# A change to a kernel

A Trainium2 kernel in raw Bass. Each change is traced through the code before it is run; then its result is given, and at the end why.

## The inputs

The reference program's inputs, by name, type and shape:

~~~text
x: float32 [1250, 512]
src: int32 [41250]
dst: int32 [41250]
L0_gnn_W1_l: float32 [512, 512]
L0_gnn_b1: float32 [512]
L0_gnn_W1_r: float32 [512, 512]
L0_gnn_W2_l: float32 [512, 512]
L0_gnn_b2: float32 [512]
L0_gnn_W2_r: float32 [512, 512]
L0_ffn_router_w1: float32 [128, 512]
L0_ffn_router_b1: float32 [128]
L0_ffn_router_w2: float32 [8, 128]
L0_ffn_router_b2: float32 [8]
L0_ffn_norm_s_w: float32 [512]
L0_ffn_norm_s_b: float32 [512]
L0_ffn_norm_t_w: float32 [512]
L0_ffn_norm_t_b: float32 [512]
L0_ffn_sp_in_w: float32 [4, 1536, 512]
L0_ffn_sp_in_b: float32 [4, 1536]
L0_ffn_sp_out_w: float32 [4, 512, 512]
L0_ffn_sp_out_b: float32 [4, 512]
L0_ffn_tq_w: float32 [4, 512, 512]
L0_ffn_tq_b: float32 [4, 512]
L0_ffn_tk_w: float32 [4, 512, 512]
L0_ffn_tk_b: float32 [4, 512]
L0_ffn_tv_w: float32 [4, 512, 512]
L0_ffn_tv_b: float32 [4, 512]
L0_ffn_tp_w: float32 [4, 512, 512]
L0_ffn_tp_b: float32 [4, 512]
L0_ffn_cross_in_w: float32 [1536, 512]
L0_ffn_cross_in_b: float32 [1536]
L0_ffn_cross_out_w: float32 [512, 512]
L0_ffn_cross_out_b: float32 [512]
L0_ffn_norm_mlp_w: float32 [512]
L0_ffn_norm_mlp_b: float32 [512]
L0_ffn_mlp_w1: float32 [2048, 512]
L0_ffn_mlp_b1: float32 [2048]
L0_ffn_mlp_w2: float32 [512, 2048]
L0_ffn_mlp_b2: float32 [512]
~~~

## The kernel

This version passes the check below. Parts that the changes do not touch are left out, as marked.

~~~python
from collections import namedtuple
from contextlib import ExitStack
import concourse.bass as bass
from concourse import mybir
F32 = mybir.dt.float32
F32R = mybir.dt.float32r
BF16 = mybir.dt.bfloat16
I32 = mybir.dt.int32
ALU = mybir.AluOpType
ACT = mybir.ActivationFunctionType
AX = mybir.AxisListType
ds = bass.ds
T, D, H, HD, NEXP = 1250, 512, 8, 64, 4
P = 125
NT = T // P
KC = D // 128
# ... lines 17 to 29 left out
CHUNKS = [(0, 512), (512, 512), (1024, 226)]
# ... lines 31 to 36 left out
ORDER = ["g1l", "g1r", "g2l", "g2r", "qs", "ks", "vs", "us", "qc", "qt", "kt", "vt", "ut", "kc", "vc", "uc"]
UNIT = {n: 4 * i for i, n in enumerate(ORDER)}
# ... lines 39 to 51 left out
class Chain:
    def __init__(self, eng, sem, base=0):
        self.eng, self.sem, self.base, self.n = eng, sem, base, 0
    def __call__(self, ins):
        self.n += 1
        ins.then_inc(self.sem, 1)
        self.eng.wait_ge(self.sem, self.base + self.n)
class Attn:
    def __init__(self, turn, causal):
        self.turn, self.causal = turn, causal
        self.S = NT // 2 if causal else NT
        self.N = H * self.S
        self.per = 2 * self.S
# ... lines 65 to 68 left out
        self.runs = [self.runs_of(k) for k in range(self.S)]
        self.cum = [sum(len(r) for r in self.runs[:k]) for k in range(self.S + 1)]
# ... lines 71 to 80 left out
    def parts(self, n):
        k = n % self.S
# ... lines 83 to 90 left out
    def runs_of(self, k):
        found = []
        for bank, (j0, count) in enumerate(self.spans):
            for part, (_, _, blocks, first) in enumerate(self.parts(k)):
                lo, hi = max(j0, first), min(j0 + count, first + blocks)
                if lo < hi:
                    found.append((bank, part, lo, hi))
# ... lines 98 to 102 left out
    def run(self, n, bank):
        upto = sum(1 for r in self.runs[n % self.S] if r[0] <= bank)
        return self.runs0 + n // self.S * self.cum[-1] + self.cum[n % self.S] + upto
    def group(self, m):
        return self.groups0 + m + 1
    def group_of(self, n):
        h, k = divmod(n, self.S)
        return 3 * h + k // 2 if self.causal else n // 2
    def pairs_of(self, m):
# ... lines 112 to 115 left out
        if second is not None:
            found.append((second, 252 * (2 * first + 2), 2 * second + 2))
        return found
    def chunks(self, m):
        found = []
        for at, (pair, offset, count) in enumerate(self.pairs_of(m)):
# ... lines 122 to 125 left out
    def gathered(self, n):
        if not self.causal:
            return (n - 3) // 2 if n >= 3 and n % 2 else None
        h, k = divmod(n, self.S)
# ... lines 130 to 132 left out
    def broadcast(self, n):
# ... lines 134 to 136 left out
        for j, (k, head, g) in enumerate(((18, 2, 2), (20, 3, 0), (23, 3, 2))):
# ... lines 138 to 149 left out
def gnn_ffn_program(nc, x, src, dst, weights, qkv_bias, out_bias, row_bias, ln_cols, mlp_b1,
                    router_w1, router_w2, router_b1, router_b2, out):
    with ExitStack() as ctx:
        def sb(name, shape, dt=F32):
            return ctx.enter_context(nc.sbuf_tensor(name, shape, dt))
        def sem(name):
            return ctx.enter_context(nc.semaphore(name))
        F = sb("F", [128, 22872])
        R = sb("R", [128, 22740], F32R)
        w_raw = sb("w_raw", [128, 2, 512])
        w_hi = sb("w_hi", [128, 4, 512], F32R)
        w_lo = sb("w_lo", [128, 4, 512], F32R)
# ... lines 162 to 183 left out
        def flat(a):
            return ps[:, 3 * a:3 * a + 3, :].rearrange("p a b -> p (a b)")
        def rows(a):
            return a.rearrange("p (i f) -> p i f", i=NT)
        def cols(a):
            return a.rearrange("p (k t) -> p k t", k=KC)
        AT = F[:, 0:NT * TA].rearrange("p (h d) -> p h d", h=NT)
        RW = rows(F[:, 12700:17820])
        ZT = cols(F[:, 17872:22872])
# ... lines 193 to 224 left out
        QK = F[:, 0:10000].rearrange("p (j m t) -> p j m t", j=2, m=KC)
        V = rows(F[:, 10000:15120])
        XR = cols(F[:, 10000:15000])
        PW = F[:, 15120:17872].rearrange("p (b t) -> p b t", b=2)
        PB = PW[:, :, 0:T]
        ACC = rows(F[:, 0:5120])
        XL = rows(F[:, 4880:10000])
        YL = V
# ... lines 233 to 239 left out
        X0 = (cols(R[:, 0:5000]), cols(R[:, 5000:10000]))
        X1 = (cols(R[:, 10000:15000]), cols(R[:, 15000:20000]))
# ... lines 242 to 250 left out
        K_CUTS = [slice(lo, min(lo + 314, T)) for lo in range(0, T, 314)]
# ... lines 252 to 254 left out
        def spread_views(K):
            whole = [t[0:P, 2:4, :].rearrange("p s (i d) -> p (s i) d", d=128) for t in (w_hi, w_lo)]
            if K.causal:
                rest = [t[0:P, 1, 0:256].rearrange("p (i d) -> p i d", d=128) for t in (w_hi, w_lo)]
# ... lines 259 to 264 left out
        def probs_run(K, n, p, part, lo, hi):
            m, (i, _, _, first) = K.group_of(n), K.parts(n)[part]
# ... lines 267 to 271 left out
        zt_d = nc.dram_tensor("zt_d", [128, KC, T], F32, kind="Internal").ap()
        xt_d = nc.dram_tensor("xt_d", [128, KC, T], F32, kind="Internal").ap()
        qc_d = nc.dram_tensor("qc_d", [128, KC, T], F32, kind="Internal").ap()
# ... lines 275 to 277 left out
        const_ok, small_in, w_split, w_used = (sem(n) for n in ("const_ok", "small_in", "w_split", "w_used"))
        w_in = [sem("w_in0"), sem("w_in1")]
        ln_names = "src0 src1 var std nrm tr ev lk"
        ln0, ln2, ln3 = (Sems(sem, n, ln_names) for n in ("lnx", "lnz", "lnm"))
        y_norm, y_ready = sem("y_norm"), sem("y_ready")
        x_in = [sem(f"x_in{i}") for i in range(3)]
        ln1 = Sems(sem, "h", "nrm tr ev lk")
        sp = {n: Sems(sem, "cut_" + n, names) for n, names in
              dict(x="hi lo", h="hi lo", s="val hi lo", os="hi lo", t="val hi lo st0 st1", ot="hi lo", oc="hi lo",
                   m="hi lo").items()}
        pj = {n: Sems(sem, "prod_" + n, names) for n, names in
              dict(g="ps a v", qk="a", v="ps v", u="a v t", uc="ps v", m1="a v t", m2="ps a v").items()}
        A = Sems(sem, "att", "qin0 qin1 cut scores negmax exp tr hi lo pv inv ihi ilo bc bot post norm lk")
        KS_, KT_, KC_ = Attn(0, False), Attn(1, True), Attn(2, False)
        KT_.after(KS_)
        KC_.after(KT_)
        ag = [Sems(sem, f"agg{n}", "hi lo pe cnt dv") for n in range(2)]
        e = Sems(sem, "edge", "in_ lk tr mm mmd mmi base flags ev")
        key_ready, lo_sq, lo_ready, oh_used, at_zero, at_added = (
            sem(n) for n in ("key_ready", "lo_sq", "lo_ready", "oh_used", "at_zero", "at_added"))
        far = Sems(sem, "far", "lk ready used added")
        at_done = sem("at_done")
        r = Sems(sem, "router", "in_ sums row tr col h he l i lk")
        bcol_in = [sem(f"bcol_in{i}") for i in range(4)]
        ocol_in = [sem(f"ocol_in{i}") for i in range(2)]
# ... lines 303 to 309 stand in the diff
            value = rinv.rearrange("p (b i) -> p i b", b=2)[:, i0:i1, :].unsqueeze(3).to_broadcast([P, i1 - i0, 2, HD])
            return hi, lo, value
        block = ctx.enter_context(nc.Block())
        @block.sync
        def _(eng):
            def load_units(unit, count, dram):
                for j in range(count):
                    if not isinstance(unit, int) or unit + j >= 2:
                        eng.wait_ge(w_split, 2 * (unit + j) - 2)
                    eng.dma_start(w_raw[:, j % 2, :], weights[ds(dram + j, 1), :, :].rearrange("a p c -> p (a c)")
                                  ).then_inc(w_in[j % 2], 16)
            def load_row(n, row):
# ... lines 322 to 330 left out
            def load_heads(K):
                for hp in range(H // 2):
                    for b in range(2):
                        if hp:
                            eng.wait_ge(A.scores, K.super((2 * hp + b - 1) * K.S - 1))
# ... lines 336 to 342 left out
            for n, (lo, hi) in enumerate(X_LOADS):
# ... lines 344 to 373 left out
            eng.dma_start(zt_d, ZT).then_inc(zt_st, 16)
            load_units(UNIT["ks"], 8, e_s * 16 + (S0 + 4))
            eng.wait_ge(pj["qk"].a, 8)
            eng.wait_ge(zt_st, 16)
            load_heads(KS_)
            load_units(UNIT["us"], 4, e_s * 16 + (S0 + 12))
            load_units(UNIT["qc"], 4, C0)
            eng.dma_start(bcol[:], qkv_bias[2 * NEXP, :, :]).then_inc(bcol_in[1], 16)
            load_row(3, e_t + ROWB["vt"])
            eng.wait_ge(sp["os"].lo, KC)
            eng.wait_ge(zt_st, 16)
            eng.dma_start(ZT, zt_d).then_inc(zt_in, 16)
            eng.wait_ge(pj["u"].v, 4)
# ... lines 387 to 400 stand in the diff
            load_units(UNIT["ut"], 4, e_t * 16 + (T0 + 12))
            eng.wait_ge(A.cut, 26 * H)
            eng.wait_ge(sp["t"].st0, 32)
            eng.wait_ge(sp["t"].st1, 32)
            eng.dma_start(XR, xt_d).then_inc(xr_in, 16)
            eng.dma_start(bcol[:], qkv_bias[2 * NEXP, :, :]).then_inc(bcol_in[3], 16)
            load_row(4, ROWB["vc"])
            eng.wait_ge(qc_st, 16 * 4)
            eng.dma_start(QK[:, 0, :, :], qc_d).then_inc(qc_in, 16)
            load_units(UNIT["kc"], 8, C0 + 4)
            eng.wait_ge(pj["qk"].a, 24)
# ... lines 412 to 415 left out
            eng.dma_start(XL[0:P], x1_d.rearrange("i p f -> p i f")).then_inc(ln3.src0, 16)
# ... lines 417 to 421 left out
            for i in range(NT):
                eng.wait_ge(fin, i + 1)
                eng.dma_start(out[i, :, :], ACC[0:P, i, :]).then_inc(out_st, 16)
            eng.wait_ge(out_st, 16 * NT)
        @block.gpsimd
        def _(eng):
# ... lines 428 to 443 left out
            def hi_part(to, a):
                return eng.tensor_tensor(to, a, zero[0:to.shape[0], :].to_broadcast(list(to.shape)), ALU.add)
            def cut_unit(u, s):
# ... lines 447 to 455 left out
                hi_part(w_hi[:, s, :], w_raw[:, s % 2, :]).then_inc(w_split, 1)
                eng.wait_ge(w_split, 2 * u + 1)
                eng.tensor_tensor(w_lo[:, s, :], w_raw[:, s % 2, :], w_hi[:, s, :].bitcast(F32), ALU.subtract
                                  ).then_inc(w_split, 1)
            def cut_units(unit, end):
                for u in range(unit, end):
                    cut_unit(u, u % 4)
            def spread(K, hp):
# ... lines 464 to 467 left out
                for part in range(2):
                    hi, lo, value = inverse_part(K, part)
                    eng.tensor_tensor(hi, value, zero[0:P, :].unsqueeze(2).unsqueeze(3).to_broadcast(list(hi.shape)),
                                      ALU.add).then_inc(A.ihi, 1)
                    eng.wait_ge(A.ihi, 2 * q + part + 1)
                    eng.tensor_tensor(lo, value, hi.bitcast(F32), ALU.subtract).then_inc(A.ilo, 1)
            def unit_r():
                eng.wait_ge(x1_st, 16 * NT)
                hi_part(ident_r[:, 0:P], ident[0:P, 0:P]).then_inc(unit_ok, 1)
                eng.tensor_tensor(ident_r[:, P:P + 1], zero[0:P, :], zero[0:P, :], ALU.add).then_inc(unit_ok, 1)
# ... lines 478 to 484 left out
            def residual_rows():
# ... lines 486 to 488 left out
                for i in range(NT):
                    y = YL[0:P, i, :]
                    eng.tensor_scalar(y, XL[0:P, i, :], mr1[0:P, i, 0:1], mr1[0:P, i, 1:2], ALU.subtract, ALU.mult
                                      ).then_inc(y_norm, 1)
                    eng.wait_ge(y_norm, i + 1)
                    eng.tensor_tensor(y, y, brow[0:P, :], ALU.add).then_inc(y_ready, 1)
# ... lines 495 to 498 left out
            def cut_heads(K):
                for hp in range(H // 2):
                    for b in range(2):
# ... lines 502 to 507 left out
                        for part, sl in enumerate(K_CUTS):
                            keys, top_ = KS[b][64:128, sl], KT[64:128, 0:sl.stop - sl.start]
                            eng.tensor_tensor(top_, keys.bitcast(F32), zero[64:128, :].to_broadcast(list(top_.shape)),
                                              ALU.add).then_inc(A.cut, 1)
                            eng.wait_ge(A.cut, n0 + 2 + 2 * part)
                            eng.tensor_tensor(keys, keys.bitcast(F32), top_.bitcast(F32), ALU.subtract
                                              ).then_inc(A.cut, 1)
                            eng.wait_ge(A.cut, n0 + 3 + 2 * part)
# ... lines 516 to 518 left out
                        eng.tensor_tensor(QSL[b], QSL[b].bitcast(F32), QSH[b].bitcast(F32), ALU.subtract
# ... lines 520 to 529 left out
                        eng.tensor_tensor(VS[b][:, :, 64:128], vh, VS[b][:, :, 0:64].bitcast(F32), ALU.subtract
                                          ).then_inc(A.cut, 1)
                    if hp:
                        if hp == 1:
                            eng.wait_ge(w_used, UNIT[("us", "ut", "uc")[K.turn]])
                        spread(K, hp - 1)
                u = UNIT[("us", "ut", "uc")[K.turn]]
# ... lines 537 to 544 left out
            cut_units(4, UNIT["us"])
            unit_r()
            cut_heads(KS_)
            cut_units(UNIT["us"] + ahead(KS_), UNIT["ut"])
# ... lines 549 to 552 left out
            for i in range(NT):
                tk = slice(P * i, P * i + P)
                eng.wait_ge(ln3.ev, i + 3)
                eng.tensor_tensor(X0[0][:, :, tk], ZT[:, :, tk], zero[:, :].unsqueeze(2).to_broadcast([128, KC, P]),
                                  ALU.add).then_inc(sp["m"].hi, 1)
# ... lines 558 to 561 left out
        def _(eng):
            def three(to, ah, al, bh, bl, first, last):
                eng.matmul(to, ah, bh, start=first, stop=False)
                eng.matmul(to, al, bh, start=False, stop=False)
                return eng.matmul(to, ah, bl, start=False, stop=last)
            def turn(L, b, i, source=None):
                eng.wait_ge(L.nrm, i + 1)
                eng.wait_ge(L.ev, i + 1)
                t = 2 if L is ln2 else b
                for k in range(KC):
                    a = TB[0:P, t, 128 * k:128 * k + 128] if source is None else source[:, 128 * k:128 * k + 128]
                    ins = eng.transpose(ps[:, 6 + b, P * k:P * k + P], a, ident[0:P, 0:P])
                ins.then_inc(L.tr, 1)
            def product_cols(J, unit, X, free, n0=0, k_ready=None, k0=0, last=None, rows=None):
                for m in range(4):
                    eng.wait_ge(w_split, 2 * (unit + m) + 2)
                    if not isinstance(n0, int) or n0 + m >= 2:
                        eng.wait_ge(free, n0 + m - 1)
                    if rows is not None and m < 2:
# ... lines 581 to 593 stand in the diff
                    eng.wait_ge(free, n0 + i - 1)
                tk = slice(P * i, P * i + P)
                if i == 0:
                    eng.wait_ge(w_split, 2 * (unit + k) + 2)
                    if ready is not None:
                        eng.wait_ge(ready, k0 + k + 1)
                ins = three(ps[0:P, 6 + i % 2, :], X[0][:, k, tk], X[1][:, k, tk],
                            w_hi[:, k, :], w_lo[:, k, :], k == 0, k == KC - 1)
                if i == NT - 1 and k < KC - 1:
                    ins.then_inc(w_used, 1)
                if k == KC - 1:
                    ins.then_inc(J.ps, 1)
                    if i == NT - 1:
                        eng.wait_ge(J.ps, n0 + NT)
                        eng.sem_inc(w_used, 1)
            def product_tile(J, i, unit, X, free, n0=0, ready=None, k0=0):
                for k in range(KC):
                    product_part(J, i, k, unit, X, free, n0, ready, k0)
            def product_rows(J, unit, X, free, n0=0, ready=None, k0=0, again=False, evicted=None):
                for lo, hi in BLOCKS:
                    for k in range(KC):
                        if lo == 0:
                            eng.wait_ge(w_split, 2 * (unit + k) + 2)
                            if ready is not None:
                                eng.wait_ge(ready, k0 + k + 1)
                        for i in range(lo, hi):
                            tk = slice(P * i, P * i + P)
# ... lines 621 to 624 left out
                            if k == 0 and i in (2, 5) and evicted is not None:
                                eng.wait_ge(evicted[0], evicted[1] - (1 if i == 2 else 0))
                            ins = three(ps[0:P, bank_of(i), :], X[0][:, k, tk], X[1][:, k, tk],
                                        w_hi[:, k, :], w_lo[:, k, :], k == 0, k == KC - 1)
                            if k == KC - 1:
                                ins.then_inc(J.ps, 1)
                        if hi == NT and k < KC - 1:
                            ins.then_inc(w_used, 1)
                eng.wait_ge(J.ps, n0 + NT)
# ... lines 634 to 695 left out
            def scores(K, n):
                h, k = divmod(n, K.S)
# ... lines 698 to 701 left out
                for i, first, blocks, _ in K.parts(n):
# ... lines 703 to 707 left out
                    while at < end:
# ... lines 709 to 715 left out
                        piece = flat(n % 2)[0:P, at:to]
# ... lines 717 to 719 left out
                        if diagonal:
                            d = max(at, d0)
                            col = d - d0 + 1 - odd
                            ins = eng.matmul(flat(n % 2)[0:P, d:to], ident_r[:, 0:P], mask_r[:, col:col + to - d],
# ... lines 724 to 726 left out
            def turn_probs(K, n):
                eng.wait_ge(A.exp, K.super(n))
                for bank, (j0, count) in enumerate(K.spans):
# ... lines 730 to 733 left out
            def values(K, m, lo, hi):
                h = m // K.G
                if lo == 0:
                    last = 2 * m + 1 if not K.causal else h * K.S + min(2 * (m % 3) + 1, K.S - 1)
# ... lines 738 to 740 left out
                    if K.held_by(m) is not None:
# ... lines 742 to 751 left out
            def spread_inverses(K, pair, j, bank):
                q = K.pairs0 + pair
                eng.wait_ge(A.ilo, 2 * q + (2 if j == 2 else 1))
                if K.turn == 0 and pair == 0 and j == 0:
                    eng.wait_ge(unit_ok, 2)
                for t, i in enumerate(range(4 * j, min(NT, 4 * j + 4))):
# ... lines 758 to 762 left out
            def attend(K):
                if K.causal:
                    eng.wait_ge(unit_ok, 1)
                    eng.wait_ge(mask_ok, 3)
                scores(K, 0)
                for n in range(K.N + 2):
                    h, k = divmod(n, K.S)
# ... lines 770 to 784 left out
                    if K.broadcast(n) is not None:
# ... lines 786 to 801 left out
            for g in range(NG):
                group(g)
                i, k = g // KC, g % KC
                if i < NT:
                    product_part(pj["g"], i, k, UNIT["g1l"], X0, pj["g"].v, ready=sp["x"].lo)
                elif i < 2 * NT:
                    product_part(pj["g"], i - NT, k, UNIT["g1r"], X0, pj["g"].v, n0=NT)
# ... lines 809 to 812 left out
            product_rows(pj["g"], UNIT["g2l"], X0, pj["g"].v, n0=2 * NT, ready=sp["h"].lo)
            product_rows(pj["g"], UNIT["g2r"], X0, pj["g"].v, n0=3 * NT, again=True)
# ... lines 815 to 820 left out
            for k in range(KC):
                ins = eng.matmul(ps[:, 5, k:k + 1], prow[:, 128 * k:128 * k + 128], ones[0:1, 0:1], start=True, stop=True)
            ins.then_inc(r.tr, 1)
            eng.wait_ge(r.in_, 32)
            eng.wait_ge(r.col, 1)
            for k in range(KC):
                ins = eng.matmul(ps[:, 5, 8:9], w1r[:, 128 * k:128 * k + 128], rt[:, 1 + k:2 + k],
                                 start=(k == 0), stop=(k == KC - 1))
            ins.then_inc(r.h, 1)
            eng.wait_ge(r.he, 1)
            eng.matmul(ps[0:1, 5, 16:24], rt[:, 5:6], w2r, start=True, stop=True).then_inc(r.l, 1)
            product_cols(pj["qk"], UNIT["qs"], X0, pj["qk"].a, n0=0, k_ready=sp["s"].lo)
            product_cols(pj["qk"], UNIT["ks"], X0, pj["qk"].a, n0=4)
# ... lines 834 to 841 stand in the diff
            product_rows(pj["v"], UNIT["vt"], X0, pj["v"].v, n0=1 * NT, evicted=(pj["qk"].a, 20))
            eng.wait_ge(pj["v"].v, 1 * NT + 8)
            attend(KT_)
            product_cols(pj["u"], UNIT["ut"], X1, pj["u"].v, n0=4, k_ready=sp["ot"].lo)
            product_cols(pj["qk"], UNIT["kc"], X0, pj["qk"].a, n0=20, k_ready=pj["u"].t, k0=4,
                         last=(pj["u"].v, 8))
            product_rows(pj["v"], UNIT["vc"], X0, pj["v"].v, n0=2 * NT, evicted=(pj["qk"].a, 24))
            eng.wait_ge(pj["v"].v, 2 * NT + 8)
            attend(KC_)
            for i in range(NT + 2):
                if i < NT:
                    product_tile(pj["uc"], i, UNIT["uc"], X1, pj["uc"].v, ready=sp["oc"].lo)
                if i >= 2:
# ... lines 855 to 857 left out
                    for k in range(KC):
# ... lines 859 to 861 left out
            def mlp(q):
                u = 8 * q + UNIT["mlp"]
                if isinstance(q, int):
                    eng.wait_ge(sp["m"].lo, NT)
                product_cols(pj["m1"], u, X0, pj["m1"].a, n0=4 * q,
                             rows=None if isinstance(q, int) else (pj["m2"].v, NT * q - 5, NT * q - 2))
                product_rows(pj["m2"], u + 4, X1, pj["m2"].v, n0=NT * q, ready=pj["m1"].t, k0=4 * q,
# ... lines 869 to 873 left out
        def _(eng):
# ... lines 875 to 878 left out
            def cols_out(L, b, i, func=ACT.Copy):
                eng.wait_ge(L.tr, i + 3)
                eng.activation(ZT[:, :, ds(i * P, P)],
                               ps[:, 6 + b, 0:KC * P].rearrange("p (k t) -> p k t", k=KC), func).then_inc(L.ev, 1)
            def cut_hi(S, get, X, affine):
                for k in range(KC):
                    if affine:
                        eng.wait_ge(S.val, k + 1)
                    eng.activation(X[0][:, k, :], get(k), ACT.Copy).then_inc(S.hi, 1)
            def bias_cols(J, unit, dst_, bias, scale, n0=0):
                for m in range(4):
                    eng.wait_ge(w_used, unit + m + 1)
                    eng.activation(dst_[:, m, :], flat(m % 2)[:, 0:T], ACT.Identity, bias=bias[:, m:m + 1],
                                   scale=scale).then_inc(J.a, 1)
            def attend(K):
                def exponentials(n):
# ... lines 895 to 897 left out
                    h = n // K.S
                    for part, (i, at, blocks, first) in enumerate(K.parts(n)):
                        u = NT * (h % 2) + i
                        ins = eng.activation(PW[0:P, n % 2, P * first:P * first + P * blocks],
                                             flat(n % 2)[0:P, at:at + P * blocks], ACT.Exp,
                                             bias=ngm[0:P, 2 * (n % 2) + part:2 * (n % 2) + part + 1],
                                             accum_out=rsum[:, h // 2 % 2, u:u + 1])
                    ins.then_inc(A.exp, 1)
                def probs_hi(n):
# ... lines 907 to 909 left out
                    for bank, part, lo, hi in K.runs[n % K.S]:
                        j0 = K.spans[bank][0]
                        eng.wait_ge(A.tr, K.bank(n, bank))
                        eng.activation(probs_run(K, n, 0, part, lo, hi),
                                       ps[0:P, 3 * (n % 2) + bank, P * (lo - j0):P * (hi - j0)]
                                       .rearrange("p (c t) -> p c t", c=hi - lo), ACT.Copy).then_inc(A.hi, 1)
                def bottom(m):
# ... lines 917 to 920 left out
                    eng.activation(comb[m % 2][:, 0:w], ps[64:128, pair_bank(m), 0:w], ACT.Copy).then_inc(A.bot, 1)
                exponentials(0)
                for n in range(K.N + 2):
# ... lines 924 to 927 left out
                    if K.gathered(n) is not None:
                        bottom(K.gathered(n))
                    if n == K.ends:
# ... lines 931 to 933 left out
                        for part in range(2):
                            hi, _, value = inverse_part(K, part)
                            eng.activation(hi, value, ACT.Copy).then_inc(A.ihi, 1)
            eng.wait_ge(e.tr, 1)
            for bank, t in ((4, loT), (5, keyT)):
                eng.activation(t[:, 0:EC].rearrange("p (q j) -> p j q", j=EJ),
                               ps[0:P, bank, 0:EC].rearrange("p (j q) -> p j q", j=EJ), ACT.Copy).then_inc(e.ev, 1)
# ... lines 941 to 946 left out
            cut_hi(sp["x"], lambda k: ZT[:, k, :], X0, False)
            def rows_hi(J, n0, first_i=0, end_i=NT, at=bank_of):
                for i in range(first_i, end_i):
                    eng.wait_ge(J.ps, n0 + i + 1)
                    eng.activation(Y[0][0:P, i, :], ps[0:P, at(i), :], ACT.Copy).then_inc(J.a, 1)
            def aggregate(layer):
                A, L = ag[layer], (ln1, ln2)[layer]
                def stage(i):
                    for h in range(2):
                        eng.wait_ge(A.pe, 2 * i + h + 1)
                        eng.activation(AS[0][h], AT[0:P, 5 * h:5 * h + 5, ds(i * P, P)], ACT.Copy).then_inc(A.hi, 1)
                def finish(i, b):
                    cols_out(L, b, i, ACT.Copy if layer else ACT.Relu)
# ... lines 960 to 991 left out
            eng.wait_ge(sp["x"].lo, KC)
            squares(0)
            for g in range(NG):
# ... lines 995 to 997 left out
                i = (g - KC - 1) // KC
                if g % KC == 1 and 0 <= i < NT:
# ... lines 1000 to 1004 left out
            cut_hi(sp["h"], lambda k: ZT[:, k, :], X0, False)
            rows_hi(pj["g"], 2 * NT)
            aggregate(1)
            eng.wait_ge(r.tr, 1)
            eng.wait_ge(x1_st, 16 * NT)
            eng.activation(prow, ps[0:1, 4, :], ACT.Copy, scale=1.0 / T).then_inc(r.row, 1)
            eng.wait_ge(r.tr, 2)
            eng.activation(rt[:, 1:5], ps[:, 5, 0:4], ACT.Copy).then_inc(r.col, 1)
            eng.wait_ge(small_in, 64)
            eng.wait_ge(r.h, 1)
            eng.activation(rt[:, 5:6], ps[:, 5, 8:9], ACT.Gelu, bias=rt[:, 0:1]).then_inc(r.he, 1)
            cut_hi(sp["s"], lambda k: PB[:, k % 2, :], X0, True)
            eng.wait_ge(biasq, 1)
# ... lines 1018 to 1035 stand in the diff
            bias_cols(pj["qk"], UNIT["kt"], QK[:, 1], bcol[:, 4:8], 1.0)
            attend(KT_)
            cut_out(sp["ot"], KT_)
            out_hi(pj["u"], 4)
            eng.wait_ge(bcol_in[3], 16)
            bias_cols(pj["qk"], UNIT["kc"], QK[:, 1], bcol[:, 4:8], 1.0)
            attend(KC_)
            cut_out(sp["oc"], KC_)
            for i in range(NT + 2):
                if i < NT:
                    eng.wait_ge(ln3.var, i + 1)
                    eng.activation(sd[0:P, i % 2, 0:1], mv[0:P, i % 2, 1:2], ACT.Sqrt, bias=eps_t[0:P, :]
                                   ).then_inc(ln3.std, 1)
                if i >= 2:
                    j = i - 2
                    eng.wait_ge(ln3.tr, j + 3)
                    for k in range(KC):
                        ins = eng.activation(ZT[:, k, P * j:P * j + P], ps[:, 4 + j % 2, P * k:P * k + P],
                                             ACT.Identity, bias=lncol[:, 5, k:k + 1], scale=lncol[:, 4, k:k + 1])
                    ins.then_inc(ln3.ev, 1)
            def mlp(q):
                for m in range(4):
# ... lines 1058 to 1061 left out
                    eng.activation(PB[:, m % 2, :], flat(m % 2)[:, 0:T], ACT.Gelu, bias=b1).then_inc(pj["m1"].a, 1)
# ... lines 1063 to 1066 left out
        def _(eng):
# ... lines 1068 to 1077 left out
            for j in range(2, NT):
                link(eng.scalar_tensor_tensor(out=h_f, in0=s_f, scalar=float(P * j), in1=h_f, op0=ALU.is_ge, op1=ALU.add))
            link(eng.scalar_tensor_tensor(out=l_f, in0=h_f, scalar=float(P), in1=s_f, op0=ALU.mult, op1=ALU.subtract))
            eng.scalar_tensor_tensor(out=k_f, in0=d_f, scalar=float(NT), in1=h_f, op0=ALU.mult, op1=ALU.add
                                     ).then_inc(e.mm, 1)
            d3 = d_f.rearrange("q (j p) -> q j p", j=EJ)
            link(eng.tensor_reduce(out=mm2[:, 0:3], in_=d3, op=ALU.min, axis=AX.X))
            eng.tensor_reduce(out=mm2[:, 3:6], in_=d3, op=ALU.max, axis=AX.X).then_inc(e.mm, 1)
# ... lines 1086 to 1091 left out
            for i in range(NT + 1):
                if i < NT:
                    for n, (lo, hi) in enumerate(X_LOADS):
# ... lines 1095 to 1097 left out
                if i:
# ... lines 1099 to 1101 left out
                    eng.tensor_scalar(XA[0:P, i - 1, :], XA[0:P, i - 1, :], mv[0:P, b, 0:1], sd[0:P, b, 1:2],
                                      ALU.subtract, ALU.mult).then_inc(ln0.nrm, 1)
# ... lines 1104 to 1107 left out
            link(eng.tensor_reduce(out=lowest, in_=four[:, 0, :, :], op=ALU.min, axis=AX.X))
            link(eng.tensor_reduce(out=highest, in_=four[:, 1, :, :], op=ALU.max, axis=AX.X))
            link(eng.tensor_scalar(ten, lowest, float(NT), None, ALU.mult))
            key4 = keyT.rearrange("p (g c) -> p g c", c=EG)
            link(eng.tensor_tensor(key4, key4, ten.unsqueeze(2).to_broadcast([P, NG, EG]), ALU.subtract))
# ... lines 1113 to 1117 left out
            link(eng.tensor_tensor(spans, highest[0:1, :], lowest[0:1, :], ALU.subtract))
            link(eng.tensor_reduce(out=top[:, 1:2], in_=spans, op=ALU.max, axis=AX.X))
            link(eng.tensor_tensor(above, highest[0:1, 0:NG - 8], lowest[0:1, 8:NG], ALU.is_ge))
            link(eng.tensor_reduce(out=top[:, 0:1], in_=above, op=ALU.max, axis=AX.X))
            eng.tensor_scalar(flags[:, 0:1], top[:, 0:1], 1.0, None, ALU.mult).then_inc(e.flags, 1)
            eng.tensor_scalar(flags[:, 1:2], top[:, 1:2], 1.0, None, ALU.mult).then_inc(e.flags, 1)
            def cut_lo(S, get, X):
                for k in range(KC):
                    eng.wait_ge(S.hi, k + 1)
                    eng.tensor_tensor(X[1][:, k, :], get(k), X[0][:, k, :].bitcast(F32), ALU.subtract).then_inc(S.lo, 1)
            def cut_affine(S, w, b, X, stored=False):
                for k in range(KC):
                    if k >= 2 and stored:
                        eng.wait_ge((S.st0, S.st1)[k % 2], 16)
                    if k >= 2:
                        eng.wait_ge(S.lo, k - 1)
                    eng.tensor_scalar(PB[:, k % 2, :], ZT[:, k, :], lncol[:, w, k:k + 1], lncol[:, b, k:k + 1],
                                      ALU.mult, ALU.add).then_inc(S.val, 1)
                    if k:
                        lo_affine(S, X, k - 1)
                lo_affine(S, X, KC - 1)
            def lo_affine(S, X, k):
                eng.wait_ge(S.hi, k + 1)
                eng.tensor_tensor(X[1][:, k, :], PB[:, k % 2, :], X[0][:, k, :].bitcast(F32), ALU.subtract
                                  ).then_inc(S.lo, 1)
            eng.wait_ge(ln0.ev, NT + 2)
            cut_lo(sp["x"], lambda k: ZT[:, k, :], X0)
            def rows_lo(J, a0, first_i=0, end_i=NT, at=bank_of):
                for i in range(first_i, end_i):
                    eng.wait_ge(J.a, a0 + i + 1)
                    eng.tensor_tensor(Y[1][0:P, i, :], ps[0:P, at(i), :], Y[0][0:P, i, :].bitcast(F32), ALU.subtract
                                      ).then_inc(J.v, 1)
            def row_bias(J, dst_, n0, i, at=bank_of):
                eng.wait_ge(J.ps, n0 + i + 1)
                eng.tensor_tensor(dst_[0:P, i, :], ps[0:P, at(i), :], brow[0:P, :], ALU.add).then_inc(J.v, 1)
            def rows_bias(J, dst_, n0, row):
                eng.wait_ge(row_in, 16 * row)
                for i in range(NT):
                    row_bias(J, dst_, n0, i)
                eng.wait_ge(J.v, n0 + NT)
                eng.sem_inc(row_free, 1)
            def aggregate(layer, nlo):
                A, L = ag[layer], (ln1, ln2)[layer]
                def stage_lo(i):
                    with eng.If(nlo > 0):
                        for h in range(2):
                            eng.wait_ge(A.hi, 2 * i + h + 1)
                            eng.tensor_tensor(AS[1][h], AT[0:P, 5 * h:5 * h + 5, ds(i * P, P)], AS[0][h].bitcast(F32),
                                              ALU.subtract).then_inc(A.lo, 1)
                def finish(i, b):
# ... lines 1168 to 1171 left out
                    if layer == 0:
# ... lines 1173 to 1175 left out
                        eng.scalar_tensor_tensor(out=TB[0:P, b, :], in0=ps[0:P, b, :], scalar=rc, in1=rw,
                                                 op0=ALU.mult, op1=ALU.add).then_inc(L.nrm, 1)
# ... lines 1178 to 1180 left out
                    c(eng.scalar_tensor_tensor(out=rw, in0=ps[0:P, b, :], scalar=rc, in1=rw, op0=ALU.mult, op1=ALU.add))
                    eng.sem_inc(A.dv, 1)
                    eng.wait_ge((L.src0, L.src1)[b], (i - b) * 8 + 16)
                    c(eng.tensor_tensor(rw, rw, TB[0:P, b, :], ALU.add))
# ... lines 1185 to 1190 left out
                    eng.tensor_scalar(TB[0:P, b, :], rw, mv[0:P, b, 0:1], sd[0:P, b, 1:2],
                                      ALU.subtract, ALU.mult).then_inc(ysum, 1)
# ... lines 1193 to 1198 left out
                    eng.tensor_scalar(TB[0:P, 2, :], TB[0:P, b, :], mv[0:P, b, 0:1], sd[0:P, b, 1:2],
                                      ALU.subtract, ALU.mult).then_inc(L.nrm, 1)
# ... lines 1201 to 1220 left out
            def add_group(g):
# ... lines 1222 to 1226 left out
                eng.tensor_tensor(to, ps[0:P, g % 4, 0:WK].rearrange("p (d h) -> p h d", h=NT), to, ALU.add
                                  ).then_inc(at_added, 1)
            def far_groups(extra):
# ... lines 1230 to 1232 left out
                with eng.If(extra > 0):
                    with eng.Fori(0, extra):
                        n = eng.snap(links)
                        eng.tensor_scalar(keyT, keyT, float(WK), None, ALU.subtract).then_inc(far.lk, 1)
                        eng.wait_ge(far.lk, n + 1)
                        eng.tensor_scalar(lowest, lowest, float(WD), float(T), ALU.add, ALU.min).then_inc(far.lk, 1)
# ... lines 1239 to 1242 left out
                        with eng.Fori(0, NG) as g:
                            now = eng.snap(done)
                            d0 = eng.value_load(first_d[0:1, ds(g, 1)], min_val=0, max_val=T)
                            for c in range(EG):
                                eng.tensor_scalar(oh_lo[:, 0, c, :], iota_b[:, 0:128], loT[:, ds(g * EG + c, 1)], 0.0,
                                                  ALU.add, ALU.is_equal)
# ... lines 1249 to 1253 left out
                            eng.tensor_tensor(to, ps[0:P, 0, 0:WK].rearrange("p (d h) -> p h d", h=NT), to, ALU.add
# ... lines 1255 to 1259 left out
            eng.wait_ge(sp["x"].lo, KC)
            eng.wait_ge(at_zero, 2)
            for g in range(NG + LAG):
# ... lines 1263 to 1266 left out
                i = (g - KC - 1) // KC
                if g % KC == 2 and 0 <= i < NT:
                    rows_lo(pj["g"], 0, i, i + 1, pair_bank)
                elif g % KC == 2 and NT <= i < 2 * NT:
# ... lines 1271 to 1281 left out
            cut_lo(sp["h"], lambda k: ZT[:, k, :], X0)
# ... lines 1283 to 1287 left out
            link(eng.tensor_tensor(rt[0:1, 24:32], ps[0:1, 5, 16:24], rt[0:1, 8:16], ALU.add))
            for j in range(2):
                lg = rt[0:1, 24 + 4 * j:28 + 4 * j]
                link(eng.tensor_reduce(out=rt[0:1, 32:33], in_=lg, op=ALU.max, axis=AX.X))
                link(eng.scalar_tensor_tensor(out=rt[0:1, 36:40], in0=lg, scalar=rt[0:1, 32:33], in1=rt[0:1, 16:20],
                                              op0=ALU.is_equal, op1=ALU.mult))
                link(eng.tensor_reduce(out=rt[0:1, 33:34], in_=rt[0:1, 36:40], op=ALU.max, axis=AX.X))
                eng.tensor_scalar(idx_i[0:1, j:j + 1], rt[0:1, 33:34], -1.0, 4.0, ALU.mult, ALU.add).then_inc(r.i, 1)
# ... lines 1296 to 1298 left out
            def attend(K):
                def greatest(n):
                    eng.wait_ge(A.scores, K.super(n))
                    for part, (_, at, blocks, _) in enumerate(K.parts(n)):
                        ins = eng.tensor_reduce(out=ngm[0:P, 2 * (n % 2) + part:2 * (n % 2) + part + 1],
                                                in_=flat(n % 2)[0:P, at:at + P * blocks], op=ALU.max, axis=AX.X,
                                                negate=True)
                    ins.then_inc(A.negmax, 1)
                def probs_lo(n):
                    for bank, part, lo, hi in K.runs[n % K.S]:
                        j0 = K.spans[bank][0]
                        eng.wait_ge(A.hi, K.run(n, bank))
                        eng.tensor_tensor(probs_run(K, n, 1, part, lo, hi),
                                          ps[0:P, 3 * (n % 2) + bank, P * (lo - j0):P * (hi - j0)]
                                          .rearrange("p (c t) -> p c t", c=hi - lo),
                                          probs_run(K, n, 0, part, lo, hi).bitcast(F32), ALU.subtract).then_inc(A.lo, 1)
                def output(m):
# ... lines 1316 to 1320 left out
                    for at, (pair, _, _) in enumerate(K.pairs_of(m)):
                        o = (ZT[64 * b:64 * b + 64, h // 2, 2 * P * pair:2 * P * pair + 2 * P]
# ... lines 1323 to 1326 left out
                        ins = eng.tensor_tensor(o, halves[0], halves[1], ALU.add)
# ... lines 1328 to 1334 left out
                def inverses_lo(pair):
                    for part in range(2):
                        eng.wait_ge(A.ihi, 2 * (K.pairs0 + pair) + part + 1)
                        hi, lo, value = inverse_part(K, part)
                        eng.tensor_tensor(lo, value, hi.bitcast(F32), ALU.subtract).then_inc(A.ilo, 1)
                def normalise(pair, j, bank):
# ... lines 1341 to 1344 left out
                    o = ZT[:, pair, P * i0:P * i1].rearrange("p (i t) -> p i t", t=P)
# ... lines 1346 to 1348 left out
                for n in range(K.N + 3):
                    if n + 1 < K.N:
                        greatest(n + 1)
                    if n < K.N:
                        probs_lo(n)
                    if n and K.gathered(n - 1) is not None:
                        output(K.gathered(n - 1))
                    if n == K.N or K.per < n < K.N and n % K.per == 1:
                        inverses(n // K.per - 1)
                    if K.broadcast(n) is not None:
                        pair, j, m = K.broadcast(n)
                        normalise(pair, j, pair_bank(m))
                    if n == K.ends:
# ... lines 1362 to 1368 stand in the diff
                        ins = eng.scalar_tensor_tensor(out=PB[:, m % 2, :], in0=flat(m % 2)[:, 0:T],
                                                       scalar=ocol[:, m:m + 1], in1=XR[:, m, :], op0=ALU.add, op1=ALU.add)
                    else:
# ... lines 1372 to 1378 stand in the diff
            cut_affine(sp["s"], 0, 1, X0)
            scaled_bias(1, bcol_in[0])
# ... lines 1381 to 1389 stand in the diff
            cut_affine(sp["t"], 2, 3, X0, stored=True)
            scaled_bias(3, bcol_in[2])
            rows_bias(pj["v"], V, 1 * NT, 4)
            attend(KT_)
            cut_lo(sp["ot"], lambda k: ZT[:, k, :], X1)
            eng.wait_ge(ocol_in[1], 16)
            eng.wait_ge(xr_in, 16)
            out_val(pj["u"], UNIT["ut"], 4, residual=True)
            rows_bias(pj["v"], V, 2 * NT, 5)
            attend(KC_)
            cut_lo(sp["oc"], lambda k: ZT[:, k, :], X1)
            J = pj["uc"]
            c = Chain(eng, ln3.lk)
            def attended(i):
                y = YL[0:P, i, :]
                eng.wait_ge(y_ready, i + 1)
# ... lines 1406 to 1412 stand in the diff
                eng.wait_ge(ln3.std, i + 1)
                c(eng.reciprocal(sd[0:P, b, 1:2], sd[0:P, b, 0:1]))
                eng.wait_ge(ln3.tr, i + 1)
                eng.tensor_scalar(TB[0:P, b, :], YL[0:P, i, :], mv[0:P, b, 0:1], sd[0:P, b, 1:2],
                                  ALU.subtract, ALU.mult).then_inc(ln3.nrm, 1)
            def lo_tile(i):
                tk = slice(P * i, P * i + P)
                eng.wait_ge(sp["m"].hi, i + 1)
                eng.tensor_tensor(X0[1][:, :, tk], ZT[:, :, tk], X0[0][:, :, tk].bitcast(F32), ALU.subtract
                                  ).then_inc(sp["m"].lo, 1)
            for i in range(NT + 3):
                if i < NT:
                    attended(i)
                if 1 <= i <= NT:
# ... lines 1427 to 1432 stand in the diff
            eng.wait_ge(pj["m2"].a, NT)
            def mlp(q):
                J1, J2 = pj["m1"], pj["m2"]
                for m in range(4):
                    eng.wait_ge(J1.a, 4 * q + m + 1)
                    if m == 0 and not isinstance(q, int):
                        eng.wait_ge(J2.ps, NT * q)
                    eng.tensor_scalar(X1[0][:, m, :], PB[:, m % 2, :], 1.0, None, ALU.mult).then_inc(J1.v, 1)
                    eng.wait_ge(J1.v, 4 * q + m + 1)
                    eng.tensor_tensor(X1[1][:, m, :], PB[:, m % 2, :], X1[0][:, m, :].bitcast(F32), ALU.subtract
                                      ).then_inc(J1.t, 1)
                for i in range(NT):
                    eng.wait_ge(J2.ps, NT * q + i + 1)
                    ins = eng.tensor_tensor(ACC[0:P, i, :], ps[0:P, bank_of(i), :], ACC[0:P, i, :], ALU.add)
# ... lines 1447 to 1453 left out
            for m in range(4):
                eng.wait_ge(J1.a, 4 * q + m + 1)
                eng.tensor_scalar(X1[0][:, m, :], PB[:, m % 2, :], 1.0, None, ALU.mult).then_inc(J1.v, 1)
                eng.wait_ge(J1.v, 4 * q + m + 1)
                eng.tensor_tensor(X1[1][:, m, :], PB[:, m % 2, :], X1[0][:, m, :].bitcast(F32), ALU.subtract
                                  ).then_inc(J1.t, 1)
            eng.wait_ge(J2.v, NT * q)
            for i in range(NT):
                eng.wait_ge(J2.ps, NT * q + i + 1)
                eng.tensor_tensor(ACC[0:P, i, :], ps[0:P, bank_of(i), :], ACC[0:P, i, :], ALU.add).then_inc(fin, 1)
                eng.wait_ge(fin, i + 1)
                eng.sem_inc(J2.v, 1)
def kernel(**inputs):
# ... lines 1467 to 1473 left out
    def by_blocks(w):
        return w.reshape(-1, 128, KC, 128).transpose(0, 3, 2, 1).reshape(-1, 128, 512)
# ... lines 1476 to 1492 left out
    data = {
# ... lines 1494 to 1503 left out
        "router_w1": f["router_w1"].T.reshape(KC, 128, 128).transpose(1, 0, 2).reshape(128, D),
# ... lines 1505 to 1518 left out
~~~

## The check

Each version is built for the chip and then run in the instruction-level simulator with its race detector on. The run must end, and the outputs must be finite and agree with the reference within bounds. A version can fail by a data race, a semaphore race, a deadlock, NaN or inf, wrong values, a read of memory that it has not written, or a refusal by the build. The simulator fills memory that was never written with NaN and refuses most reads of bytes that still belong to an earlier tile.

## Change 1, to the kernel above

~~~diff
--- before.py
+++ after.py
@@ -303,7 +303,7 @@
         row_in, row_free, xr_in, qc_st, qc_in, zt_in, x1_st, fin, out_st, biasq, mask_ok, ysum, zt_st, held = (
             sem(n) for n in ("row_in", "row_free", "xr_in", "qc_st", "qc_in", "zt_in", "x1_st", "fin", "out_st",
                              "biasq", "mask_ok", "ysum", "zt_st", "held"))
-        unit_ok = sem("unit_ok")
+        unit_ok, acc_ok = sem("unit_ok"), sem("acc_ok")
         def inverse_part(K, part):
             i0, i1, views = spread_views(K)[part]
             hi, lo = (v.rearrange("p i (b d) -> p i b d", b=2) for v in views)
@@ -387,14 +387,14 @@
             eng.dma_start(ocol[:], out_bias[ds(e_t + NEXP, 1), :, :].rearrange("a p c -> p (a c)")
                           ).then_inc(ocol_in[1], 16)
             load_units(UNIT["qt"], 4, e_t * 16 + T0)
+            for k in range(KC):
+                eng.wait_ge(sp["t"].val, k + 1)
+                eng.dma_start(xt_d[:, k, :], PB[:, k % 2, :]).then_inc((sp["t"].st0, sp["t"].st1)[k % 2], 16)
             for m in range(4):
                 eng.wait_ge(pj["qk"].a, 9 + m)
                 eng.dma_start(qc_d[:, m, :], QK[:, 0, m, :]).then_inc(qc_st, 16)
             eng.dma_start(bcol[:], qkv_bias[ds(e_t + NEXP, 1), :, :].rearrange("a p c -> p (a c)")
                           ).then_inc(bcol_in[2], 16)
-            for k in range(KC):
-                eng.wait_ge(sp["t"].val, k + 1)
-                eng.dma_start(xt_d[:, k, :], PB[:, k % 2, :]).then_inc((sp["t"].st0, sp["t"].st1)[k % 2], 16)
             load_units(UNIT["kt"], 8, e_t * 16 + (T0 + 4))
             eng.wait_ge(pj["qk"].a, 20)
             load_heads(KT_)
@@ -581,13 +581,19 @@
                         eng.wait_ge(rows[0], rows[1 + m])
                     if last is not None and m < 2:
                         eng.wait_ge(last[0], last[1] - 1 + m)
-                    for c, (lo, n) in enumerate(CHUNKS):
+                    def part(k, lo, n):
+                        wk = slice(128 * k, 128 * k + 128)
+                        return three(flat(m % 2)[:, lo:lo + n], w_hi[:, m, wk], w_lo[:, m, wk],
+                                     X[0][:, k, lo:lo + n], X[1][:, k, lo:lo + n], k == 0, k == KC - 1)
+                    if m == 0 and k_ready is not None:
                         for k in range(KC):
-                            if m == 0 and c == 0 and k_ready is not None:
-                                eng.wait_ge(k_ready, k0 + k + 1)
-                            wk = slice(128 * k, 128 * k + 128)
-                            ins = three(flat(m % 2)[:, lo:lo + n], w_hi[:, m, wk], w_lo[:, m, wk],
-                                        X[0][:, k, lo:lo + n], X[1][:, k, lo:lo + n], k == 0, k == KC - 1)
+                            eng.wait_ge(k_ready, k0 + k + 1)
+                            for lo, n in CHUNKS:
+                                ins = part(k, lo, n)
+                    else:
+                        for lo, n in CHUNKS:
+                            for k in range(KC):
+                                ins = part(k, lo, n)
                     ins.then_inc(w_used, 1)
             def product_part(J, i, k, unit, X, free, n0=0, ready=None, k0=0):
                 if k == 0 and (not isinstance(n0, int) or n0 + i >= 2):
@@ -834,8 +840,8 @@
             product_rows(pj["v"], UNIT["vs"], X0, pj["v"].v, n0=0 * NT, evicted=(pj["qk"].a, 8))
             eng.wait_ge(pj["v"].v, 0 * NT + 8)
             attend(KS_)
-            product_cols(pj["u"], UNIT["us"], X1, pj["u"].v, k_ready=sp["os"].lo)
-            product_cols(pj["qk"], UNIT["qc"], X0, pj["qk"].a, n0=8, k_ready=pj["u"].t,
+            product_cols(pj["u"], UNIT["us"], X0, pj["u"].v, k_ready=sp["os"].lo)
+            product_cols(pj["qk"], UNIT["qc"], X1, pj["qk"].a, n0=8, k_ready=pj["u"].t,
                          last=(pj["u"].v, 4))
             product_cols(pj["qk"], UNIT["qt"], X0, pj["qk"].a, n0=12, k_ready=sp["t"].lo)
             product_cols(pj["qk"], UNIT["kt"], X0, pj["qk"].a, n0=16)
@@ -1018,18 +1024,18 @@
             bias_cols(pj["qk"], UNIT["qs"], QK[:, 0], bcol_q, SCALE)
             bias_cols(pj["qk"], UNIT["ks"], QK[:, 1], bcol[:, 4:8], 1.0)
             attend(KS_)
-            def cut_out(S, K):
+            def cut_out(S, K, X=X1):
                 eng.wait_ge(A.norm, 3 * (K.pairs0 + H // 2))
-                cut_hi(S, lambda k: ZT[:, k, :], X1, False)
-            def out_hi(J, n0):
+                cut_hi(S, lambda k: ZT[:, k, :], X, False)
+            def out_hi(J, n0, X=X0):
                 for m in range(4):
                     eng.wait_ge(J.v, n0 + m + 1)
-                    eng.activation(X0[0][:, m, :], PB[:, m % 2, :], ACT.Copy).then_inc(J.a, 1)
-            cut_out(sp["os"], KS_)
-            out_hi(pj["u"], 0)
+                    eng.activation(X[0][:, m, :], PB[:, m % 2, :], ACT.Copy).then_inc(J.a, 1)
+            cut_out(sp["os"], KS_, X0)
+            out_hi(pj["u"], 0, X1)
+            cut_hi(sp["t"], lambda k: PB[:, k % 2, :], X0, True)
             eng.wait_ge(biasq, 2)
             bias_cols(pj["qk"], UNIT["qc"], QK[:, 0], bcol_q, SCALE)
-            cut_hi(sp["t"], lambda k: PB[:, k % 2, :], X0, True)
             eng.wait_ge(biasq, 3)
             eng.wait_ge(qc_st, 16 * 4)
             bias_cols(pj["qk"], UNIT["qt"], QK[:, 0], bcol_q, SCALE)
@@ -1362,7 +1368,7 @@
                         inverses_lo(H // 2 - 1)
                 for j in range(3):
                     normalise(H // 2 - 1, j, 7 - j % 2)
-            def out_val(J, unit, n0, residual=False):
+            def out_val(J, unit, n0, residual=False, X=X0):
                 for m in range(4):
                     eng.wait_ge(w_used, unit + m + 1)
                     if residual:
@@ -1372,7 +1378,7 @@
                         ins = eng.tensor_scalar(PB[:, m % 2, :], flat(m % 2)[:, 0:T], ocol[:, m:m + 1], None, ALU.add)
                     ins.then_inc(J.v, 1)
                     eng.wait_ge(J.a, n0 + m + 1)
-                    eng.tensor_tensor(X0[1][:, m, :], PB[:, m % 2, :], X0[0][:, m, :].bitcast(F32), ALU.subtract
+                    eng.tensor_tensor(X[1][:, m, :], PB[:, m % 2, :], X[0][:, m, :].bitcast(F32), ALU.subtract
                                       ).then_inc(J.t, 1)
             eng.wait_ge(small_in, 64)
             eng.wait_ge(r.h, 1)
@@ -1381,9 +1387,9 @@
             rows_bias(pj["v"], V, 0 * NT, 3)
             link = Chain(eng, A.lk)
             attend(KS_)
-            cut_lo(sp["os"], lambda k: ZT[:, k, :], X1)
+            cut_lo(sp["os"], lambda k: ZT[:, k, :], X0)
             eng.wait_ge(ocol_in[0], 16)
-            out_val(pj["u"], UNIT["us"], 0)
+            out_val(pj["u"], UNIT["us"], 0, X=X1)
             scaled_bias(2, bcol_in[1])
             eng.wait_ge(zt_in, 16)
             eng.wait_ge(pj["u"].t, 4)
@@ -1406,7 +1412,6 @@
                 eng.wait_ge(J.ps, i + 1)
                 eng.tensor_tensor(y, ps[0:P, 6 + i % 2, :], y, ALU.add).then_inc(J.v, 1)
                 eng.wait_ge(J.v, i + 1)
-                c(eng.tensor_tensor(ACC[0:P, i, :], y, XL[0:P, i, :], ALU.add))
                 stat(ln3, i % 2, y, c)
             def normed(i):
                 b = i % 2
@@ -1427,6 +1432,11 @@
                     normed(i - 1)
                 if i >= 3:
                     lo_tile(i - 3)
+            for i in range(NT):
+                if i == NT - 1:
+                    eng.wait_ge(acc_ok, 1)
+                eng.tensor_tensor(ACC[0:P, i, :], YL[0:P, i, :], XL[0:P, i, :], ALU.add).then_inc(acc_ok, 1)
+            eng.wait_ge(acc_ok, NT)
             eng.wait_ge(row_in, 16 * 7)
             for i in range(NT):
                 eng.tensor_tensor(ACC[0:P, i, :], ACC[0:P, i, :], brow[0:P, :], ALU.add).then_inc(pj["m2"].a, 1)
~~~

### Trace

1. Hunks in order.
- A new semaphore `acc_ok`.
- Sync: the four `xt_d` stores of `PB` move ahead of the four `qc_d` stores and the `bcol` load.
- `product_cols`: for `m == 0` with `k_ready`, k becomes the outer loop and the chunks the inner one.
- PE: the `us` product reads X0, `qc` reads X1.
- Scalar: `cut_out`/`out_hi` take X; `cut_hi(sp["t"])` moves ahead of `bias_cols` for `qc`.
- Vector: `out_val` and `cut_lo` for `os` follow the swap.
- Vector: the ACC sum leaves `attended` for a loop after the last `lo_tile`, counted by `acc_ok`.

2. Semaphores. The printed names add up to about 155 before the change, so one more stays below the 256 on the core, of which some are reserved.

3. New loop order in `product_cols`. `flat(a)` is three banks, and `CHUNKS` starts at 0, 512 and 1024, so each chunk is one whole bank or the head of one. Trip k=0 opens banks 0, 1, 2 with `start=True`, k=1 adds to each, and k=3 closes them. Does opening three groups at once clear another group's bits? The PSUM page of the Trainium skill says a first matmul clears the bits of its own bank and quadrants only, so no. The last `ins` is k=3 of chunk 1024. Matmuls complete in program order, so `w_used` still means the whole unit is read.

4. Banks 1 and 2 are now written after `k_ready` 1 where it was 4. Is their former data evicted by then?
- `us`: `os.lo` ≥ 1 comes from vector after its `attend(KS_)`, and needs `os.hi` 1 from scalar after its own `attend`.
- `qc`: `last` gives `u.v` ≥ 3 before m=0, the eviction of all of flat(0).
- `qt`: `free` is `qk.a` ≥ 11, the eviction of `qc` m=2.
- `qs`: `s.lo` 1 follows both engines' `aggregate(1)`.
- `kc`: `u.v` ≥ 7, likewise.
- `ut`: as `us`.
All are closed by waits that stand before the first matmul.

5. X0/X1 swap, writers against readers. `cut_out(sp["os"], KS_, X0)` writes X0 after `A.norm` reaches its final count. The norms depend on every output, and so on every value matmul. `cut_lo` uses the same X0 and `product_cols(pj["u"], UNIT["us"], X0…)` reads it: names agree. `out_hi(…, X1)` and `out_val(…, X=X1)` fill X1, and `qc` reads X1 on `u.t` k+1. `J.t` follows the wait on `J.a`, so both halves are present.

6. `t` goes back into X0. Can `cut_hi(sp["t"])` write X0[0] while the `us` product reads it? `out_hi` waited for `u.v` 4; that increment follows `wait_ge(w_used, unit + 4)`, the end of the `us` product. Vector's `lo_affine` follows the same wait on its own queue. The `qc` product reads only X1, so it may run beside this. X1 is next reused by the KT attention, whose `load_heads(KT_)` follows `wait_ge(pj["qk"].a, 20)`, later than `qc`'s last read. The later `ut`, `kc` and `uc` calls keep the defaults, X1, X0 and X1, matching their PE lines.

7. Deadlock through the new order? Scalar must finish `cut_hi(t)` before it evicts `qc`. `cut_hi(t)` k=2 needs `t.val` 3, vector needs `st0` ≥ 16, and that needs sync to reach the `xt_d` stores. Sync first runs `load_units(UNIT["qt"], 4…)` with `qt` = 36. The last, unit 39, waits for `w_split` 76, so unit 37 must be cut. Slot 37 % 4 = 1 held unit 33, which is `qc` m=1. PE reaches m=0 with `qk.a` ≥ 7 and m=1 with `qk.a` ≥ 8, both already given by `ks`, plus `u.v` 3 and 4. Only m=2 needs `qk.a` 9, the first `qc` eviction. So unit 33 is used without any `qc` eviction, unit 37 can be cut, and sync proceeds. The exact wait in `cut_unit` is left out; the slot reuse needs no more than unit 33.

8. From there: stores k=0 and k=1 raise `st0` and `st1` to 16, vector writes `PB` k=2 and k=3, scalar cuts them, then evicts `qc`. PE m=2 and m=3 follow, and sync's `qc_d` stores wait for `qk.a` 9 to 12. The scalar wait `qc_st` 64 before `qt` is met afterwards. The circle does not close.

9. `PB` reuse. `cut_affine` k=0 writes after `u.t` 4, hence after `J.a` 4, the last `out_hi` read. k=2 waits for the store and for `S.lo` ≥ 1. No reader is lost.

10. A dependency that the old order supplied: `cut_affine(t)` used to end after `bias_cols` for `qc`, so `scaled_bias(3, bcol_in[2])` came after those reads of `bcol_q`. Now vector reaches it earlier. Can it overwrite `bcol_q` under `qc`? Its input arrives on `bcol_in[2]`, whose DMA sync issues after `wait_ge(pj["qk"].a, 9 + m)` for m=3, that is `qk.a` ≥ 12. All four `qc` activations are then complete. The same order covers the load overwriting `bcol` itself. The helper's body is left out, but it is handed that semaphore and cannot use the new bias before it.

11. `ZT`: its reload waits for `os.lo` KC, which follows both readers.

12. ACC loop. ACC row 9 is F 4608:5120, and XL row 0 is F 4880:5392: they overlap by 240 columns. Does ACC[9] destroy XL[0] before i=0 read it? At i=9, `wait_ge(acc_ok, 1)` holds until i=0 has completed. ACC[8] ends at 4608, below XL. Gpsimd's read of XL[0] is covered by `y_ready` seen in `attended`.

13. Are `YL` and `XL` still intact at the end? YL is F 10000:15120; the MLP's gelu writes `PB` from 15120. `normed` only reads YL. The ZT stores start at 17872. No printed writer touches either. The sum's operands and order are those of the old line. `wait_ge(acc_ok, NT)` stands before the brow additions.

14. The removed `c(...)` also carried a wait. Next is `stat`, which reads y after `wait_ge(J.v, i + 1)`, and writes `mv[b]` last read by `normed(i-2)`, earlier on the same queue than that awaited add. `Chain` counts its own calls, so its waits shift along with its increments.

15. Weighing: no fault is established. The riskiest new access is the early `scaled_bias(3)` write to `bcol_q`, closed by the `bcol_in[2]` load behind `qk.a` 12; second is ACC[9] over XL[0], closed by `acc_ok` 1. The forecast is that the version passes, with left-out waits as the remaining doubt.

Verdict before the run: it passes the check (chance of passing: 84 in 100).

### Result

The version passed the check. It also gave the right result on a Trainium2 chip.

## Why change 1 passed

A near version failed with a data race:

~~~text
RaceCondition: Single-core race (core 0)
WRITE(F) without proper synchronization with prior op READ(F) which is DVE instruction #1710, but this WRITE is only synchronized with DVE instructions through #1706.
Prior Instruction I-21652 : DVE TensorTensor out=[dt.float32@F_set:[[22872, 125], [1, 512]]] in=[dt.float32@F_set+10000:[[22872, 125], [1, 512]], dt.float32@F_set+4880:[[22872, 125], [1, 512]]] op=AluOpType.add  update:S[acc_ok]++1
Current Instruction I-21661 : DVE TensorTensor out=[dt.float32@F_set+4608:[[22872, 125], [1, 512]]] in=[dt.float32@F_set+14608:[[22872, 125], [1, 512]], dt.float32@F_set+9488:[[22872, 125], [1, 512]]] op=AluOpType.add  update:S[acc_ok]++1
~~~

From that version to this one:

~~~diff
--- before.py
+++ after.py
@@ -1434,4 +1434,6 @@
                     lo_tile(i - 3)
             for i in range(NT):
+                if i == NT - 1:
+                    eng.wait_ge(acc_ok, 1)
                 eng.tensor_tensor(ACC[0:P, i, :], YL[0:P, i, :], XL[0:P, i, :], ALU.add).then_inc(acc_ok, 1)
             eng.wait_ge(acc_ok, NT)
~~~

The easiest place to break is the new sum loop on the Vector queue. `ACC` row 9 is F 4608:5120 and `XL` row 0 is F 4880:5392, so the trip i=9 overwrites 240 columns that the trip i=0 reads. In the removed line each sum went through `c(...)`, whose `wait_ge` held the queue until that sum had completed. The new loop has no wait per trip; only `if i == NT - 1:` with `eng.wait_ge(acc_ok, 1)` stands between reader and writer. The i=0 sum raises `acc_ok` on completion, so the row 9 write starts after that read is finished.

The near version lacks just these two lines. Its message names the pair: I-21652, DVE instruction #1710, reads F+4880, and I-21661 writes F+4608 while synchronised only through #1706. The rule comes from the message: with no wait, queue order on the Vector engine does not count as synchronisation. The other rows need nothing, since `ACC` row 8 ends at 4608, below `XL`. The near version on a chip is not run.

The trace in hindsight. The forecast was right. Step 12 decided it: its overlap of 240 columns and its closing line, `acc_ok` 1, are the pair and the wait that the near run shows. Recounted and correct: 155 semaphore names, `w_split` 76 for unit 39, unit 37 in slot 1 after unit 33, `qk.a` 7, 8 and 9 for `qc`, and `qk.a` 12 before `bcol_in[2]`. Step 15 ranked the `bcol_q` write above the ACC overlap. Steps 4, 5, 6, 7, 10, 13 and 14 rested partly on left-out lines: Vector's `aggregate(1)` call, the norms, the attention buffers, `cut_unit`, `scaled_bias`, unseen writers and `stat`. The pass settles these doubts for the checker, and the correct chip result agrees.

To carry over. When a chained Vector operation is moved into a loop without a wait per trip, compute the byte ranges of every trip's output against earlier trips' inputs, and check that a wait or an explicit drain covers each overlap even on that one engine.
